# Finer pipelining of the second layer norm's transposes, PE warm-up bank moved, gate transpose and W2 bias matmuls issued earlier

A Trainium2 kernel in raw Bass, reviewed for correctness before it was run.

## The reference

~~~python
import numpy as np
import jax
import jax.numpy as jnp
def _softmax(x, axis=-1):
    return jax.nn.softmax(x, axis=axis)
def _gelu(x):
    return jax.nn.gelu(x, approximate=True)
def _silu(x):
    return jax.nn.silu(x)
def _sigmoid(x):
    return jax.nn.sigmoid(x)
def _layernorm(x, axis=-1, eps=1e-05):
    m = jnp.mean(x, axis=axis, keepdims=True)
    v = jnp.var(x, axis=axis, keepdims=True)
    return (x - m) / jnp.sqrt(v + eps)
def _scatter_add(tgt, idx, src, axis=0):
    return tgt.at[idx].add(src)
def _segment_sum(src, seg, n):
    return jax.ops.segment_sum(src, seg, n)
kernel_name = 'mk_gnn_ffn_d1_gnn_r32_d41fe6'
def setup_inputs(seed: int=0):
    np.random.seed(seed)
    _w = jnp.asarray
    def _rec_inputs():
        import jax
        import jax.numpy as jnp
        _gk = jax.random.key(seed)
        x = -0.0005963 + 1.001 * jax.random.normal(jax.random.fold_in(_gk, 1), (96, 1024), jnp.float32)
        src = jax.random.randint(jax.random.fold_in(_gk, 2), (1536,), 0, 96, jnp.int32)
        dst = jnp.minimum((96 * jax.random.uniform(jax.random.fold_in(_gk, 3), (1536,)) ** 2.0).astype(jnp.int32), 3071)
        _o = jnp.argsort(dst, stable=True)
        src = src[_o]
        dst = dst[_o]
        edge_type_5 = jax.random.randint(jax.random.fold_in(_gk, 12), (1536,), 0, 5, jnp.int32)
        return (x, src, dst, edge_type_5)
    x, src, dst, edge_type_5 = _rec_inputs()
    def _L0_gnn_setup():
        import jax, jax.numpy as jnp
        import numpy as np
        N = 96
        E = 3072
        IN_F = 1024
        OUT_F = 1024
        H = 16
        D = OUT_F // H
        NUM_ETYPES = 4
        def _build_mask(edge_index, edge_type, edge_type_weights, dtype):
            src, dst = (edge_index[0], edge_index[1])
            w = jax.nn.softplus(edge_type_weights)
            mask = jnp.full((N, N), -jnp.inf, dtype=dtype)
            mask = mask.at[src, dst].set(w[edge_type - 1])
            diag = jnp.diagonal(mask)
            idx = jnp.arange(N)
            mask = mask.at[idx, idx].set(jnp.where(jnp.isneginf(diag), w[3], diag))
            return mask
        key = jax.random.key(seed)
        ks = jax.random.split(key, 20)
        p = lambda k, shape: jax.random.normal(k, shape, dtype=jnp.float32) * 0.02
        return {'x': jax.random.normal(ks[0], (N, IN_F), dtype=jnp.float32), 'edge_index': jax.random.randint(ks[1], (2, E), 0, N), 'edge_type': jax.random.randint(ks[2], (E,), 1, NUM_ETYPES + 1), 'edge_type_weights': jnp.ones((NUM_ETYPES,), jnp.float32) + 0.1 * jax.random.normal(ks[3], (NUM_ETYPES,), dtype=jnp.float32), 'wq': p(ks[4], (OUT_F, IN_F)), 'bq': p(ks[5], (OUT_F,)), 'wk': p(ks[6], (OUT_F, IN_F)), 'bk': p(ks[7], (OUT_F,)), 'wv': p(ks[8], (OUT_F, IN_F)), 'bv': p(ks[9], (OUT_F,)), 'wiq': p(ks[10], (OUT_F, OUT_F)), 'biq': p(ks[11], (OUT_F,)), 'wik': p(ks[12], (OUT_F, OUT_F)), 'bik': p(ks[13], (OUT_F,)), 'wiv': p(ks[14], (OUT_F, OUT_F)), 'biv': p(ks[15], (OUT_F,)), 'wo': p(ks[16], (OUT_F, OUT_F)), 'bo': p(ks[17], (OUT_F,))}
    _L0_gnn_all = _L0_gnn_setup()
    _L0_gnn_in = {k: v for k, v in _L0_gnn_all.items() if k in ('edge_type_weights', 'wq', 'bq', 'wk', 'bk', 'wv', 'bv', 'wiq', 'biq', 'wik', 'bik', 'wiv', 'biv', 'wo', 'bo')}
    del _L0_gnn_all
    def _L0_ffn_setup():
        import jax, jax.numpy as jnp
        import numpy as np
        from jax import lax
        D = 1024
        H = 128
        E = 8
        TOPK = 2
        key = jax.random.key(seed)
        ks = jax.random.split(key, 7)
        s = 0.02
        return {'x': jax.random.normal(ks[0], (2, 64, D), dtype=jnp.float32), 'W1': jax.random.normal(ks[1], (E, D, H), dtype=jnp.float32) * s, 'b1': jnp.zeros((E, H), dtype=jnp.float32), 'W2': jax.random.normal(ks[2], (E, H, D), dtype=jnp.float32) * s, 'b2': jnp.zeros((E, D), dtype=jnp.float32), 'Wr': jax.random.normal(ks[3], (D, E), dtype=jnp.float32) * s, 'br': jnp.zeros((E,), dtype=jnp.float32)}
    _L0_ffn_all = _L0_ffn_setup()
    _L0_ffn_in = {k: v for k, v in _L0_ffn_all.items() if k in ('W1', 'b1', 'W2', 'b2', 'Wr', 'br')}
    del _L0_ffn_all
    return {'x': x, 'src': src, 'dst': dst, 'edge_type_5': edge_type_5, 'L0_gnn_edge_type_weights': _L0_gnn_in['edge_type_weights'], 'L0_gnn_wq': _L0_gnn_in['wq'], 'L0_gnn_bq': _L0_gnn_in['bq'], 'L0_gnn_wk': _L0_gnn_in['wk'], 'L0_gnn_bk': _L0_gnn_in['bk'], 'L0_gnn_wv': _L0_gnn_in['wv'], 'L0_gnn_bv': _L0_gnn_in['bv'], 'L0_gnn_wiq': _L0_gnn_in['wiq'], 'L0_gnn_biq': _L0_gnn_in['biq'], 'L0_gnn_wik': _L0_gnn_in['wik'], 'L0_gnn_bik': _L0_gnn_in['bik'], 'L0_gnn_wiv': _L0_gnn_in['wiv'], 'L0_gnn_biv': _L0_gnn_in['biv'], 'L0_gnn_wo': _L0_gnn_in['wo'], 'L0_gnn_bo': _L0_gnn_in['bo'], 'L0_ffn_W1': _L0_ffn_in['W1'], 'L0_ffn_b1': _L0_ffn_in['b1'], 'L0_ffn_W2': _L0_ffn_in['W2'], 'L0_ffn_b2': _L0_ffn_in['b2'], 'L0_ffn_Wr': _L0_ffn_in['Wr'], 'L0_ffn_br': _L0_ffn_in['br']}
def reference(x, src, dst, edge_type_5, L0_gnn_edge_type_weights, L0_gnn_wq, L0_gnn_bq, L0_gnn_wk, L0_gnn_bk, L0_gnn_wv, L0_gnn_bv, L0_gnn_wiq, L0_gnn_biq, L0_gnn_wik, L0_gnn_bik, L0_gnn_wiv, L0_gnn_biv, L0_gnn_wo, L0_gnn_bo, L0_ffn_W1, L0_ffn_b1, L0_ffn_W2, L0_ffn_b2, L0_ffn_Wr, L0_ffn_br):
    import jax
    import jax.numpy as jnp
    def _L0_gnn_ref(x, edge_index, edge_type, edge_type_weights, wq, bq, wk, bk, wv, bv, wiq, biq, wik, bik, wiv, biv, wo, bo):
        import jax, jax.numpy as jnp
        import numpy as np
        N = 96
        E = 3072
        IN_F = 1024
        OUT_F = 1024
        H = 16
        D = OUT_F // H
        NUM_ETYPES = 4
        def _build_mask(edge_index, edge_type, edge_type_weights, dtype):
            src, dst = (edge_index[0], edge_index[1])
            w = jax.nn.softplus(edge_type_weights)
            mask = jnp.full((N, N), -jnp.inf, dtype=dtype)
            mask = mask.at[src, dst].set(w[edge_type - 1])
            diag = jnp.diagonal(mask)
            idx = jnp.arange(N)
            mask = mask.at[idx, idx].set(jnp.where(jnp.isneginf(diag), w[3], diag))
            return mask
        q = x @ wq.T + bq
        k = x @ wk.T + bk
        v = x @ wv.T + bv
        q2 = (q @ wiq.T + biq).reshape(N, H, D).transpose(1, 0, 2)
        k2 = (k @ wik.T + bik).reshape(N, H, D).transpose(1, 0, 2)
        v2 = (v @ wiv.T + biv).reshape(N, H, D).transpose(1, 0, 2)
        mask = _build_mask(edge_index, edge_type, edge_type_weights, x.dtype)
        scale = 1.0 / np.sqrt(D).astype(np.float32)
        scores = jnp.einsum('hnd,hmd->hnm', q2, k2) * scale + mask[None]
        attn = jax.nn.softmax(scores, axis=-1)
        out = jnp.einsum('hnm,hmd->hnd', attn, v2)
        out = out.transpose(1, 0, 2).reshape(N, OUT_F)
        return out @ wo.T + bo
    def _L0_ffn_ref(x, W1, b1, W2, b2, Wr, br):
        import jax, jax.numpy as jnp
        import numpy as np
        from jax import lax
        D = 1024
        H = 128
        E = 8
        TOPK = 2
        B, S, _ = x.shape
        xf = x.reshape(-1, D)
        logits = xf @ Wr + br
        topv, _ = lax.top_k(logits, TOPK)
        thresh = topv[:, TOPK - 1:TOPK]
        masked = jnp.where(logits >= thresh, logits, -jnp.inf)
        weights = jax.nn.softmax(masked, axis=-1)
        h = jax.nn.gelu(jnp.einsum('td,edh->eth', xf, W1) + b1[:, None, :], approximate=False)
        expert_out = jnp.einsum('eth,ehd->etd', h, W2) + b2[:, None, :]
        out = jnp.einsum('etd,te->td', expert_out, weights)
        return out.reshape(B, S, D)
    edge_index = jnp.stack([src, dst])
    x = x + _L0_gnn_ref(_layernorm(x, axis=-1), edge_index, edge_type_5, L0_gnn_edge_type_weights, L0_gnn_wq, L0_gnn_bq, L0_gnn_wk, L0_gnn_bk, L0_gnn_wv, L0_gnn_bv, L0_gnn_wiq, L0_gnn_biq, L0_gnn_wik, L0_gnn_bik, L0_gnn_wiv, L0_gnn_biv, L0_gnn_wo, L0_gnn_bo)
    x = x + _L0_ffn_ref(_layernorm(x, axis=-1)[None], L0_ffn_W1, L0_ffn_b1, L0_ffn_W2, L0_ffn_b2, L0_ffn_Wr, L0_ffn_br)[0]
    return x
_drawn_inputs = setup_inputs
def setup_inputs(seed=0):
    import zlib
    import numpy as np
    out = dict(_drawn_inputs(seed))
    spreads = {'L0_ffn_b1': (0.0, 0.776), 'L0_ffn_b2': (0.0, 0.1), 'L0_ffn_br': (0.0, 0.1)}
    factors = {'L0_gnn_edge_type_weights': 6.846,
     'L0_gnn_wq': 3.931,
     'L0_gnn_bq': 8.0,
     'L0_gnn_wk': 3.886,
     'L0_gnn_bk': 8.0,
     'L0_gnn_bv': 6.284,
     'L0_gnn_wiq': 4.098,
     'L0_gnn_biq': 8.0,
     'L0_gnn_wik': 3.725,
     'L0_gnn_bik': 8.0,
     'L0_gnn_biv': 3.635}
    for name, (base, spread) in spreads.items():
        noise = np.random.default_rng([zlib.crc32(name.encode()), seed]).standard_normal(out[name].shape)
        drawn = base * np.exp(spread * noise) if base else spread * noise
        out[name] = jnp.asarray(drawn.astype(out[name].dtype))
    for name, factor in factors.items():
        out[name] = (out[name] * factor).astype(out[name].dtype)
    return out
~~~

## The kernel before

This version passed the check below.

Parts that the change does not touch are left out, as marked.

~~~python
from contextlib import ExitStack
import concourse.bass as bass
from concourse import mybir
ALU = mybir.AluOpType
ACT = mybir.ActivationFunctionType
F32 = mybir.dt.float32
F32R = mybir.dt.float32r
BF16 = mybir.dt.bfloat16
I32 = mybir.dt.int32
AX_X = mybir.AxisListType.X
P = 128
N = 96
D = 1024
KT = D // P
HEADS = 16
HD = D // HEADS
EDGES = 1536
EC = EDGES // P
EXPERTS = 8
TYPES = 4
EPS = 1e-5
SCALE = 1.0 / HD ** 0.5
ABSENT = -1.0e30
WQ, WK, WIQ, WIK, WV, WIV, WO, W1, W2 = range(9)
MATS = 9
STATIONARY = (WQ, WIQ, WIK)
HALF_FIRST = (WK, WV, WIV, W1)
PER = 2
HALF = D // 2
KG = KT // 2
CPM = 4
CHUNKS = MATS * CPM
ORDER = [(m, i) for m in (WQ, WK) for i in range(CPM)]
ORDER += [(WIQ, 0), (WV, 0), (WIQ, 1), (WIK, 0), (WV, 1), (WIK, 1), (WIQ, 2), (WV, 2), (WIQ, 3), (WIK, 2), (WV, 3), (WIK, 3)]
ORDER += [(m, i) for m in (WIV, WO, W1, W2) for i in range(CPM)]
WHOLE = [c for c in range(CHUNKS) if ORDER[c][0] in STATIONARY]
SPLIT = [c for c in range(CHUNKS) if ORDER[c][0] not in STATIONARY]
DIGIT = 16
RING = 8
PARTS = 5
WARM = 8
WARM_2 = 4
WARM_LN = 10
ACC = 3
def gnn_ffn_kernel(nc, xT, x, weights, cols, edge_cols, edge_rows, type_weights, bo, b1, br, b2, out):
    ctx = ExitStack()
    with ctx:
        def sb(name, shape, dt=F32):
            return ctx.enter_context(nc.sbuf_tensor(name, shape, dt))
        def bank(name):
            return ctx.enter_context(nc.psum_tensor(name, [P, 512], F32))
        def sem(name):
            return ctx.enter_context(nc.semaphore(name))
        ring = sb("ring", [P, RING, KG, HALF])
        w_hi = sb("w_hi", [P, PARTS, KG, HALF], F32R)
        w_lo = sb("w_lo", [P, PARTS, KG, HALF], F32R)
        xc = sb("xc", [P, KT, N])
        q = sb("q", [P, KT, N])
        k = sb("k", [P, KT, N])
# ... lines 60 to 63 left out
        ao = k
        xnT = q
        a_hi = sb("a_hi", [P, KT, N], F32R)
        a_lo = sb("a_lo", [P, KT, N], F32R)
        g_hi = sb("g_hi", [P, KT, N], F32R)
        g_lo = sb("g_lo", [P, KT, N], F32R)
# ... lines 70 to 73 left out
        x1_all = sb("x1_all", [P, D])
        x1 = x1_all[0:N, :]
        hid_all = sb("hid_all", [P, D])
        hid = hid_all[0:N, :]
        res = v2n[:, :, :].rearrange("p h d -> p (h d)")
        x1_sq = [t[0:N, :, :].rearrange("p t n -> p (t n)")[:, 0:HALF] for t in (q2, k2)]
        b1_all = sb("b1_all", [P, D])
        b1_sb = b1_all[0:N, :]
        x1_sum = sb("x1_sum", [N, 2])
        x1_mean = sb("x1_mean", [N, 1])
        x1_var = sb("x1_var", [N, 2])
        part = sb("part", [P, 2, N])
# ... lines 86 to 191 left out
        x1_ready = sem("x1_ready")
        x1_centered = sem("x1_centered")
        x1_squared = sem("x1_squared")
        xnT_done = sem("xnT_done")
        xn_hi = sem("xn_hi")
        xnT_out = sem("xnT_out")
        xn_lo = sem("xn_lo")
        logits_done = sem("logits_done")
        logits_ready = sem("logits_ready")
        gate_exped = sem("gate_exped")
        gate_ready = sem("gate_ready")
        gateT_done = sem("gateT_done")
        gateT_out = sem("gateT_out")
        hid_ready = sem("hid_ready")
        gelu_done = sem("gelu_done")
        weighed = sem("weighed")
        hidT_done = sem("hidT_done")
        hid_hi = sem("hid_hi")
        hid_lo = sem("hid_lo")
        res_ready = sem("res_ready")
        stored = sem("stored")
        block = ctx.enter_context(nc.Block())
        def half(t, p):
            return t[:, PER * p:PER * (p + 1), :]
        def quad(t, i):
            return t[:, KG * i:KG * (i + 1), :]
        def cut(t, i):
            return t[:, HALF * i:HALF * (i + 1)]
        def quad_psum(b):
            return b[:, 0:KG * N].rearrange("p (t n) -> p t n", t=KG)
        nat_bank = {(WK, 0): acc[1], (WK, 1): acc[2], (WV, 0): stat, (WV, 1): stat, (WIV, 0): acc[0],
                    (WIV, 1): acc[1], (WO, 0): acc[2], (WO, 1): stat, (W1, 0): acc[0], (W1, 1): acc[1],
                    (W2, 0): acc[2], (W2, 1): stat}
        W2_QUARTERS = ((stat, 0, HALF // 2), (acc[0], HALF // 2, HALF))
        def chunk_of(c):
            m, i = ORDER[c]
            return (m, i % 2, i // 2) if m in HALF_FIRST else (m, i // 2, i % 2)
        def parts_of(c):
            return SPLIT.index(c) % PARTS
        def acc_of(c):
            return acc[WHOLE.index(c) % ACC]
        def landed(engine, c):
            engine.wait_ge(w_landed[c % RING], 16 * (c // RING + 1))
        @block.sync
        def _(sp):
# ... lines 237 to 245 left out
            for i in range(3):
                sp.wait_ge(res_ready, i + 1)
                lo, hi = (0, HALF, 3 * HALF // 2, D)[i:i + 2]
                sp.dma_start(out[:, lo:hi], res[:, lo:hi]).then_inc(stored, 16)
            sp.wait_ge(stored, 16 * 3)
        @block.gpsimd
        def _(pool):
# ... lines 253 to 279 left out
            pool.wait_ge(xn_landed, 32)
            pool.tensor_tensor(x1[:, :], x1[:, :], hid[:, :], ALU.add).then_inc(xb_ready, 1)
            pool.wait_ge(var_out, 2)
            pool.tensor_tensor(rstd_n[:, 1:2], rscr_n[:, 1:2], mhalf[:, :], ALU.pow).then_inc(rstd_n_ready, 1)
        @block.scalar
        def _(act):
# ... lines 286 to 291 left out
            act.activation(sq[:, :, :], xc[:, :, :], ACT.Square).then_inc(squared, 1)
            act.copy(g_hi[:, :, :], xc[:, :, :]).then_inc(xc_hi, 1)
            for i in range(3):
                act.wait_ge(keys_done, i + 1)
                act.copy(keys[:, 512 * i:512 * (i + 1)], aux[i][:, :]).then_inc(keys_out, 1)
            def split_hi(c):
                landed(act, c)
                if SPLIT.index(c) >= PARTS:
                    act.wait_ge(chunk_done, SPLIT[SPLIT.index(c) - PARTS] + 1)
                act.copy(w_hi[:, parts_of(c)], ring[:, c % RING]).then_inc(hi_done, 1)
            def natural_out(m, h, done):
                act.wait_ge(chunk_done, ORDER.index((m, 2 * h + 1)) + 1)
                act.activation(cut(nat, h), nat_bank[m, h][0:N, :], ACT.Copy, scale=rstd_n[:, 0:1]).then_inc(done, 1)
            for c in range(4, 8):
                split_hi(c)
# ... lines 307 to 322 left out
            def gelu(i):
                act.wait_ge(hid_ready, i + 1)
                act.activation(cut(hid, i), cut(hid, i), ACT.Gelu).then_inc(gelu_done, 1)
                act.wait_ge(gelu_done, i + 1)
                act.wait_ge(gate_ready, 1)
# ... lines 328 to 331 left out
            def hidden_hi(i):
                act.wait_ge(hidT_done, i + 1)
                act.copy(quad(g_hi, i), quad_psum(aux[i])).then_inc(hid_hi, 1)
            def probT_copy(g):
                act.wait_ge(probT_done, g + 1)
                act.copy(probT[0:N, g], aux[g][0:N, 0:4 * N].rearrange("p (h n) -> p h n", h=4)).then_inc(probT_out, 1)
            def v2n_copy(i):
                act.wait_ge(chunk_done, 22 + 2 * i)
                act.copy(v2n[:, 8 * i:8 * i + 8], nat_bank[WIV, i][0:N, :].rearrange("p (h d) -> p h d", h=8))\
                    .then_inc(v2n_out, 1)
            def attention_hi(i):
                act.wait_ge(ao_ready, i + 1)
                act.copy(quad(a_hi, i), quad(ao, i)).then_inc(ao_hi, 1)
            def value_hi(i):
                act.wait_ge(v_ready, i + 1)
                act.copy(quad(a_hi, i), quad(v, i)).then_inc(v_hi, 1)
            split_hi(12)
            split_hi(15)
# ... lines 350 to 361 left out
            act.wait_ge(cells_done, 1)
            act.dma_start(x1[:, :], x).then_inc(xn_landed, 16)
            act.dma_start(hid[:, :], bo.to_broadcast([N, D])).then_inc(xn_landed, 16)
            act.dma_start(b1_sb[:, :], b1.to_broadcast([N, D])).then_inc(small_landed, 16)
            probT_copy(0)
            probT_copy(1)
            softmax_exp(2)
            v2n_copy(0)
            softmax_exp(3)
            split_hi(24)
            attention_hi(0)
            split_hi(25)
            probT_copy(2)
            probT_copy(3)
            v2n_copy(1)
            split_hi(26)
            act.dma_start(b2_sb, b2).then_inc(b2_landed, 16)
            split_hi(27)
            attention_hi(1)
            for c in range(28, 31):
                split_hi(c)
            for i in range(2):
                act.wait_ge(xnT_done, i + 1)
                act.copy(quad(a_hi, i), quad_psum(aux[i])).then_inc(xn_hi, 1)
            for i in range(2):
                act.wait_ge(xn_lo, i + 1)
                act.copy(quad(xnT, i), quad_psum(aux[i])).then_inc(xnT_out, 1)
            for i in range(2):
                act.activation(x1_sq[i], cut(hid, i), ACT.Square, scale=1.0 / D ** 0.5, accum_out=x1_var[:, i:i + 1])\
                    .then_inc(x1_squared, 1)
            split_hi(31)
            split_hi(32)
            act.wait_ge(logits_ready, 1)
            act.activation(gate[:, :], logit[:, :], ACT.Exp, bias=ntop[:, :]).then_inc(gate_exped, 1)
            act.activation(ntop[:, :], ntop[:, :], ACT.Gelu)
            split_hi(33)
            gelu(0)
            hidden_hi(0)
            split_hi(34)
            gelu(1)
            split_hi(35)
            hidden_hi(1)
        @block.vector
        def _(dve):
            steps = [0]
            def then(ins):
                steps[0] += 1
                ins.then_inc(step, 1)
                dve.wait_ge(step, steps[0])
            def pair(c):
                return acc_of(c)[:, 0:PER * N].rearrange("p (t n) -> p t n", t=PER)
            def biases(m, p):
                return bias[:, m, PER * p:PER * (p + 1)].unsqueeze(2).to_broadcast([P, PER, N])
            rstd_pair = rstd[:, :].unsqueeze(1).to_broadcast([P, PER, N])
            dve.wait_ge(x_landed, 16)
            dve.tensor_reduce(part[:, 0], x_sb[:, :, :].rearrange("p t n -> p n t"), axis=AX_X, op=ALU.add)\
                .then_inc(part_ready, 1)
            dve.wait_ge(mean_done, 1)
            for i in range(2):
                dve.tensor_tensor(quad(xc, i), quad(x_sb, i), stat[:, 0:N].unsqueeze(1).to_broadcast([P, KG, N]),
                                  ALU.subtract).then_inc(centered, 1)
            dve.wait_ge(squared, 1)
            dve.tensor_reduce(part[:, 1], sq[:, :, :].rearrange("p t n -> p n t"), axis=AX_X, op=ALU.add)\
                .then_inc(sq_ready, 1)
            dve.wait_ge(rows_landed, 16)
            dve.tensor_copy(erow_b, erow).then_inc(rows_ready, 1)
            dve.wait_ge(edges_landed, 16)
            then(dve.tensor_copy(ecol_f[:, :, :], ecol[:, :, :]))
            then(dve.tensor_scalar(code[:, :], ecol_f[:, 2, :], 0.0, float(TYPES), ALU.is_equal, ALU.mult))
            then(dve.tensor_tensor(code[:, :], code[:, :], ecol_f[:, 2, :], ALU.add))
            dve.wait_ge(const_done, 8)
            dve.tensor_tensor(code[:, :], code[:, :], weight_of_col[:, :], ALU.mult).then_inc(codes_ready, 1)
            then(dve.scalar_tensor_tensor(key_col[:, :], ecol_f[:, 0, :], float(N), ecol_f[:, 1, :],
                                          ALU.mult, ALU.add))
            dve.wait_ge(var_done, 1)
            dve.tensor_scalar(rscr_n[:, 0:1], stat[0:N, 128:129], EPS, None, ALU.add).then_inc(var_out, 1)
            dve.wait_ge(rstd_n_ready, 1)
            dve.tensor_scalar(rdiag[:, :], ident[0:N, 0:N], rstd_n[:, 0:1], None, ALU.mult).then_inc(rdiag_ready, 1)
            dve.wait_ge(rstd_done, 1)
            then(dve.tensor_copy(rstd[:, :], stat[:, 256:256 + N]))
            dve.wait_ge(cols_landed, 16)
            def evacuate(c):
                m, p = ORDER[c]
                dve.wait_ge(chunk_done, c + 1)
                if m == WQ:
                    then(dve.tensor_tensor(half(q, p), pair(c), rstd_pair, ALU.mult))
                    dve.tensor_tensor(half(q, p), half(q, p), biases(0, p), ALU.add).then_inc(evac, 1)
                else:
                    to = {WIQ: q2, WIK: k2}[m]
                    b = {WIQ: 2, WIK: 3}[m]
                    dve.tensor_tensor(half(to, p), pair(c), biases(b, p), ALU.add).then_inc(evac, 1)
            def count_later():
                dve.wait_ge(keys_out, 3)
                for c in range(EC):
                    last = dve.scalar_tensor_tensor(same[:, P * c:P * (c + 1)], keys[:, P * c:P * (c + 1)],
                                                    key_col[:, c:c + 1], later[:, :], ALU.is_equal, ALU.mult,
                                                    accum_out=dup[:, 0, c:c + 1])
                then(last)
            def one_hot_sources():
                then(dve.scalar_tensor_tensor(dup[:, 1], dup[:, 0], float(P), ecol_f[:, 0, :], ALU.mult, ALU.add))
                dve.tensor_tensor(src_hot[:, :, :], iota_f[:, :].unsqueeze(1).to_broadcast([P, EC, N]),
                                  dup[:, 1, :].unsqueeze(2).to_broadcast([P, EC, N]), ALU.is_equal)\
                    .then_inc(src_ready, 1)
            def build_mask():
                dve.wait_ge(tw_ready, 1)
                then(dve.scalar_tensor_tensor(tw[:, 1, :], tw[:, 0, :], 0.0, tw[:, 3, :], ALU.max, ALU.add))
                dve.wait_ge(cells_done, 1)
                then(dve.scalar_tensor_tensor(cell[:, :], ident[0:N, 0:N], 2.0 * TYPES / DIGIT, aux[3][0:N, 0:N],
                                              ALU.mult, ALU.add))
                then(dve.tensor_scalar(mask[:, :], cell[:, :], 0.0, ABSENT, ALU.is_equal, ALU.mult))
                then(dve.tensor_scalar(digit_i[:, :], cell[:, :].bitcast(I32), 22, 7,
                                       ALU.logical_shift_right, ALU.bitwise_and))
                then(dve.tensor_copy(cell[:, :], digit_i[:, :]))
                for t in range(TYPES):
                    then(dve.tensor_scalar(cell_t[:, :], cell[:, :], float((0, 2, 3, 4)[t]), tw[:, 1, t:t + 1],
                                           ALU.is_equal, ALU.mult))
                    then(dve.tensor_tensor(mask[:, :], mask[:, :], cell_t[:, :], ALU.add))
            def scores(g):
                dve.wait_ge(scores_done, g // 2 + 1)
                s = prob[0:N, g]
                dve.scalar_tensor_tensor(s, aux[g][0:N, 0:4 * N].rearrange("p (h n) -> p h n", h=4), SCALE,
                                         mask[:, :].unsqueeze(1).to_broadcast([N, 4, N]), ALU.mult, ALU.add)\
                    .then_inc(scores_out, 1)
                dve.wait_ge(scores_out, g + 1)
                then(dve.tensor_reduce(smax[:, g], s, axis=AX_X, op=ALU.max))
                dve.tensor_scalar(smax[:, g], smax[:, g], -1.0, None, ALU.mult).then_inc(prob_ready, 1)
            def normalise(g):
                dve.wait_ge(exped, g + 1)
                s = prob[0:N, g]
                then(dve.reciprocal(sinv[:, g], ssum[:, g]))
                dve.tensor_tensor(s, s, sinv[:, g].unsqueeze(2).to_broadcast([N, 4, N]), ALU.mult)\
                    .then_inc(prob_normed, 1)
            def split_lo(c):
                dve.wait_ge(hi_done, SPLIT.index(c) + 1)
                dve.tensor_tensor(w_lo[:, parts_of(c)], ring[:, c % RING], w_hi[:, parts_of(c)].bitcast(F32),
                                  ALU.subtract).then_inc(lo_done, 1)
            def key_tiles(i):
                dve.wait_ge(kT_done, i + 1)
# ... lines 500 to 507 left out
            def value_lo(i):
                dve.wait_ge(v_ready, i + 1)
                dve.wait_ge(v_hi, i + 1)
                dve.tensor_tensor(quad(a_lo, i), quad(v, i), quad(a_hi, i).bitcast(F32), ALU.subtract).then_inc(v_lo, 1)
            evacuate(0)
            dve.wait_ge(xc_hi, 1)
            dve.tensor_tensor(g_lo[:, :, :], xc[:, :, :], g_hi[:, :, :].bitcast(F32), ALU.subtract).then_inc(xc_lo, 1)
            evacuate(1)
            evacuate(2)
# ... lines 517 to 541 left out
            def attention_lo(i):
                dve.wait_ge(ao_ready, i + 1)
                dve.wait_ge(ao_hi, i + 1)
                dve.tensor_tensor(quad(a_lo, i), quad(ao, i), quad(a_hi, i).bitcast(F32), ALU.subtract)\
                    .then_inc(ao_lo, 1)
            def first_residual(i):
                dve.wait_ge(chunk_done, 27 + i)
                dve.scalar_tensor_tensor(cut(x1, i), nat_bank[WO, i][0:N, :], 1.0, cut(x1, i), ALU.mult, ALU.add,
                                         accum_out=x1_sum[:, i:i + 1]).then_inc(x1_ready, 1)
            scores(0)
            scores(1)
            normalise(0)
            normalise(1)
            split_lo(18)
            evacuate(16)
            split_lo(20)
            evacuate(17)
            split_lo(21)
            split_lo(22)
            evacuate(19)
            value_tiles(1)
# ... lines 563 to 565 left out
            normalise(2)
            split_lo(23)
            normalise(3)
            attention_sum(0)
            split_lo(24)
            attention_lo(0)
            split_lo(25)
            split_lo(26)
            attention_sum(1)
            attention_lo(1)
            split_lo(27)
            split_lo(28)
            dve.wait_ge(xb_ready, 1)
            first_residual(0)
            first_residual(1)
            dve.wait_ge(x1_ready, 2)
            then(dve.tensor_scalar(x1_mean[:, :], x1_sum[:, 0:1], x1_sum[:, 1:2], 1.0 / D, ALU.add, ALU.mult))
            for i in range(2):
                dve.tensor_scalar(cut(hid, i), cut(x1, i), x1_mean[:, :], None, ALU.subtract).then_inc(x1_centered, 1)
            for i in range(2):
                dve.wait_ge(xn_hi, i + 1)
                dve.tensor_tensor(quad(a_lo, i), quad_psum(aux[i]), quad(a_hi, i).bitcast(F32), ALU.subtract)\
                    .then_inc(xn_lo, 1)
            split_lo(29)
            dve.wait_ge(x1_squared, 2)
            dve.tensor_scalar(rscr_n[:, 1:2], x1_var[:, 0:1], x1_var[:, 1:2], EPS, ALU.add, ALU.add).then_inc(var_out, 1)
            split_lo(30)
            dve.wait_ge(logits_done, 1)
            dve.wait_ge(small_landed, 48)
            dve.wait_ge(rstd_n_ready, 2)
            then(dve.scalar_tensor_tensor(logit[:, :], aux[2][0:N, 0:EXPERTS], rstd_n[:, 1:2], br_sb[:, :],
                                          ALU.mult, ALU.add))
            then(dve.max(top[:, :], logit[:, :]))
            dve.tensor_scalar(ntop[:, :], top[:, 0:1], -1.0, None, ALU.mult).then_inc(logits_ready, 1)
            dve.wait_ge(gate_exped, 1)
            then(dve.scalar_tensor_tensor(gate[:, :], logit[:, :], top[:, 1:2], gate[:, :], ALU.is_ge, ALU.mult))
            then(dve.tensor_reduce(gsum[:, 0:1], gate[:, :], axis=AX_X, op=ALU.add))
            then(dve.reciprocal(gsum[:, 1:2], gsum[:, 0:1]))
            dve.tensor_scalar(gate[:, :], gate[:, :], gsum[:, 1:2], None, ALU.mult).then_inc(gate_ready, 1)
            def hidden(i):
                dve.wait_ge(chunk_done, 30 + 2 * i)
                dve.scalar_tensor_tensor(cut(hid, i), nat_bank[W1, i][0:N, :], rstd_n[:, 1:2], cut(b1_sb, i),
                                         ALU.mult, ALU.add).then_inc(hid_ready, 1)
            def hidden_lo(i):
                dve.wait_ge(hid_hi, i + 1)
                dve.tensor_tensor(quad(g_lo, i), quad_psum(aux[i]), quad(g_hi, i).bitcast(F32), ALU.subtract)\
                    .then_inc(hid_lo, 1)
            hidden(0)
            split_lo(31)
            dve.wait_ge(gateT_done, 1)
            dve.tensor_copy(gateT[:, :], aux[3][0:EXPERTS, 0:N]).then_inc(gateT_out, 1)
            split_lo(32)
            hidden_lo(0)
            hidden(1)
            split_lo(33)
            split_lo(34)
            hidden_lo(1)
            split_lo(35)
            for i in range(3):
                dve.wait_ge(chunk_done, 36 + i)
                lo, hi = (0, HALF, 3 * HALF // 2, D)[i:i + 2]
                to = (nat_bank[W2, 0], stat, acc[0])[i]
                dve.tensor_tensor(res[:, lo:hi], to[0:N, lo % HALF:lo % HALF + hi - lo], x1[:, lo:hi], ALU.add)\
                    .then_inc(res_ready, 1)
        @block.tensor
        def _(pe):
            def stationary_chunk(c, rhs, ready):
                landed(pe, c)
                if WHOLE.index(c) >= ACC:
                    pe.wait_ge(evac, WHOLE.index(c) - ACC + 1)
                w = ring[:, c % RING].rearrange("p a b -> p (a b)").rearrange("p (t k j) -> p t k j", t=PER, k=KT)
                for t in range(PER):
                    for kt in range(KT):
                        if t == 0:
                            ready(kt)
                        last = nc.tensor.matmul(acc_of(c)[:, N * t:N * (t + 1)], w[:, t, kt],
                                                rhs[:, kt], start=(kt == 0), stop=(kt == KT - 1))
                last.then_inc(chunk_done, 1)
            def nothing(kt):
                pass
            def split_chunk(c, hi, lo, bank=None, first=0, end=HALF):
                m, kg, h = chunk_of(c)
                pe.wait_ge(lo_done, SPLIT.index(c) + 1)
                out_ = (bank or nat_bank[m, h])[0:N, first:end]
                for i in range(KG):
                    kt = KG * kg + i
                    nc.tensor.matmul(out_, hi[:, kt], w_hi[:, parts_of(c), i, first:end], start=(m != W2 and kg == 0 and i == 0),
                                     stop=False)
                    nc.tensor.matmul(out_, hi[:, kt], w_lo[:, parts_of(c), i, first:end], start=False, stop=False)
                    last = nc.tensor.matmul(out_, lo[:, kt], w_hi[:, parts_of(c), i, first:end], start=False,
                                            stop=(kg == 1 and i == KG - 1))
                last.then_inc(chunk_done, 1)
            def keep_warm(n):
                idle = mean_w[:, :].bitcast(BF16)
                for i in range(n):
                    nc.tensor.matmul(aux[3][:, 0:2 * P], idle[:, 0:P], idle[:, :], start=True, stop=True)
            pe.wait_ge(warm_ready, 1)
            for i in range(WARM):
                nc.tensor.matmul(acc[ACC - 1][:, :], warm[:, 0:P], warm[:, :], start=True, stop=True)
            pe.wait_ge(const_done, 8)
            pe.wait_ge(part_ready, 1)
            nc.tensor.matmul(stat[:, 0:N], mean_w[:, :], part[:, 0], start=True, stop=True).then_inc(mean_done, 1)
            for i in range(WARM_2):
                nc.tensor.matmul(acc[ACC - 1][:, :], warm[:, 0:P], warm[:, :], start=True, stop=True)
            def ready_centered(kt):
                if kt % 4 == 0:
                    pe.wait_ge(centered, kt // 4 + 1)
            stationary_chunk(0, xc, ready_centered)
            pe.wait_ge(sq_ready, 1)
            nc.tensor.matmul(stat[0:N, 128:129], part[:, 1], mean_w[:, 0:1], start=True, stop=True).then_inc(var_done, 1)
            stationary_chunk(1, xc, nothing)
            pe.wait_ge(rdiag_ready, 1)
            nc.tensor.matmul(stat[:, 256:256 + N], ones[:, :], rdiag[:, :], start=True, stop=True).then_inc(rstd_done, 1)
            pe.wait_ge(rows_ready, 1)
            for i in range(3):
                nc.tensor.matmul(aux[i][:, :], key_w[:, :], erow_b[:, 512 * i:512 * (i + 1)],
                                 start=True, stop=True).then_inc(keys_done, 1)
            def natural_transposed(to, rows, i):
                for t in range(KG):
                    kt = KG * i + t
                    last = nc.tensor.transpose(to[:, N * t:N * (t + 1)], rows[:, P * kt:P * (kt + 1)], ident[0:N, 0:N])
                return last
            stationary_chunk(2, xc, nothing)
            stationary_chunk(3, xc, nothing)
            pe.wait_ge(xc_lo, 1)
            pe.wait_ge(evac, 2)
            split_chunk(4, g_hi, g_lo)
            split_chunk(5, g_hi, g_lo)
            pe.wait_ge(evac, 3)
            split_chunk(6, g_hi, g_lo)
            pe.wait_ge(k_nat, 1)
            pe.wait_ge(keys_out, 3)
            natural_transposed(aux[0], nat, 0).then_inc(kT_done, 1)
            split_chunk(7, g_hi, g_lo)
            def ready_q(kt):
                if kt == 0:
                    pe.wait_ge(evac, 4)
            def ready_k(kt):
                if kt % KG == 0:
                    pe.wait_ge(k_ready, kt // KG + 1)
            stationary_chunk(8, q, ready_q)
            pe.wait_ge(k_nat, 2)
            natural_transposed(aux[1], nat, 1).then_inc(kT_done, 1)
            split_chunk(9, g_hi, g_lo)
            stationary_chunk(10, q, nothing)
            pe.wait_ge(src_ready, 1)
            pe.wait_ge(dst_ready, 1)
            for c in range(EC):
                last = nc.tensor.matmul(aux[3][0:N, 0:N], src_hot[:, c], dst_hot[:, c],
                                        start=(c == 0), stop=(c == EC - 1))
            last.then_inc(cells_done, 1)
            stationary_chunk(11, k, ready_k)
            split_chunk(12, g_hi, g_lo)
            stationary_chunk(13, k, nothing)
            pe.wait_ge(v_nat, 1)
            natural_transposed(aux[0], nat, 0).then_inc(vT_done, 1)
            stationary_chunk(14, q, nothing)
            def all_scores(half):
                for h in range(8 * half, 8 * half + 8):
                    g, i, s = 2 * (h // 8) + h % 2, (h % 8) // 2, HD * (h % 2)
                    last = nc.tensor.matmul(aux[g][0:N, N * i:N * (i + 1)], q2[s:s + HD, h // 2], k2[s:s + HD, h // 2],
                                            start=True, stop=True)
                last.then_inc(scores_done, 1)
            pe.wait_ge(evac, WHOLE.index(13) + 1)
            pe.wait_ge(v_ready, 1)
            all_scores(0)
            split_chunk(15, g_hi, g_lo)
            stationary_chunk(16, q, nothing)
            stationary_chunk(17, k, nothing)
            split_chunk(18, g_hi, g_lo)
            stationary_chunk(19, k, nothing)
            pe.wait_ge(v_nat, 2)
            natural_transposed(stat, nat, 1).then_inc(vT_done, 1)
            pe.wait_ge(v_lo, 1)
            split_chunk(20, a_hi, a_lo)
            pe.wait_ge(evac, len(WHOLE))
            all_scores(1)
            def probs_transposed(g):
                pe.wait_ge(prob_normed, g + 1)
                for i in range(4):
                    last = nc.tensor.transpose(aux[g][0:N, N * i:N * (i + 1)], prob[0:N, g, i], ident[0:N, 0:N])
                last.then_inc(probT_done, 1)
            def attend(i):
                pe.wait_ge(v2n_out, i + 1)
                pe.wait_ge(probT_out, 2 * i + 2)
                for t in range(4):
                    for s in range(2):
                        h = 2 * (4 * i + t) + s
                        g, j = 2 * (h // 8) + h % 2, (h % 8) // 2
                        last = nc.tensor.matmul(aux[i][HD * s:HD * (s + 1), N * t:N * (t + 1)], v2n[:, h],
                                                probT[0:N, g, j], start=True, stop=True)
                last.then_inc(heads_done, 1)
            probs_transposed(0)
            probs_transposed(1)
            pe.wait_ge(v_lo, 2)
            split_chunk(21, a_hi, a_lo)
            split_chunk(22, a_hi, a_lo)
            attend(0)
            split_chunk(23, a_hi, a_lo)
            probs_transposed(2)
            probs_transposed(3)
            pe.wait_ge(ao_lo, 1)
            split_chunk(24, a_hi, a_lo)
            attend(1)
            split_chunk(25, a_hi, a_lo)
            pe.wait_ge(ao_lo, 2)
            split_chunk(26, a_hi, a_lo)
            split_chunk(27, a_hi, a_lo)
            keep_warm(WARM_LN)
            pe.wait_ge(x1_centered, 1)
            natural_transposed(aux[0], hid, 0).then_inc(xnT_done, 1)
            pe.wait_ge(x1_centered, 2)
            natural_transposed(aux[1], hid, 1).then_inc(xnT_done, 1)
            keep_warm(WARM_LN)
            pe.wait_ge(xn_lo, 1)
            split_chunk(28, a_hi, a_lo)
            pe.wait_ge(xn_lo, 2)
            pe.wait_ge(xnT_out, 2)
            for kt in range(KT):
                last = nc.tensor.matmul(aux[2][0:N, 0:EXPERTS], xnT[:, kt], wr[:, kt], start=(kt == 0), stop=(kt == KT - 1))
            last.then_inc(logits_done, 1)
            split_chunk(29, a_hi, a_lo)
            split_chunk(30, a_hi, a_lo)
            pe.wait_ge(gate_ready, 1)
            nc.tensor.transpose(aux[3][0:EXPERTS, 0:N], gate[:, :], ident[0:N, 0:N]).then_inc(gateT_done, 1)
            split_chunk(31, a_hi, a_lo)
            pe.wait_ge(weighed, 1)
            natural_transposed(aux[0], hid, 0).then_inc(hidT_done, 1)
            pe.wait_ge(gateT_out, 1)
            pe.wait_ge(b2_landed, 16)
            nc.tensor.matmul(nat_bank[W2, 0][0:N, :], gateT[:, :], cut(b2_sb, 0), start=True, stop=False)
            for to, first, end in W2_QUARTERS:
                nc.tensor.matmul(to[0:N, first:end], gateT[:, :], b2_sb[:, HALF + first:HALF + end], start=True, stop=False)
            pe.wait_ge(hid_lo, 1)
            split_chunk(32, g_hi, g_lo)
            pe.wait_ge(weighed, 2)
            natural_transposed(aux[1], hid, 1).then_inc(hidT_done, 1)
            for quarter in W2_QUARTERS:
                split_chunk(33, g_hi, g_lo, *quarter)
            pe.wait_ge(hid_lo, 2)
            split_chunk(34, g_hi, g_lo)
            for quarter in W2_QUARTERS:
                split_chunk(35, g_hi, g_lo, *quarter)
def kernel(x, src, dst, edge_type_5, L0_gnn_edge_type_weights, L0_gnn_wq, L0_gnn_bq, L0_gnn_wk, L0_gnn_bk, L0_gnn_wv,
           L0_gnn_bv, L0_gnn_wiq, L0_gnn_biq, L0_gnn_wik, L0_gnn_bik, L0_gnn_wiv, L0_gnn_biv, L0_gnn_wo, L0_gnn_bo,
           L0_ffn_W1, L0_ffn_b1, L0_ffn_W2, L0_ffn_b2, L0_ffn_Wr, L0_ffn_br):
    import numpy as np
    import concourse.bacc as bacc
    from concourse.bass_utils import run_bass_kernel_spmd
    a = np.asarray
    def stationary(w_out_in):
        return a(w_out_in).reshape(CPM, PER, P, KT, P).transpose(0, 4, 1, 3, 2).reshape(CPM, P, KG, HALF)
    def moving(w_in_out, half_first=False):
        order = (3, 0, 2, 1, 4) if half_first else (0, 3, 2, 1, 4)
        return w_in_out.reshape(2, KG, P, 2, HALF).transpose(order).reshape(CPM, P, KG, HALF)
    mats = [stationary(L0_gnn_wq), moving(a(L0_gnn_wk).T, half_first=True), stationary(L0_gnn_wiq),
            stationary(L0_gnn_wik), moving(a(L0_gnn_wv).T, half_first=True),
            moving(a(L0_gnn_wiv).T, half_first=True), moving(a(L0_gnn_wo).T), moving(a(L0_ffn_W1).transpose(1, 0, 2), half_first=True), moving(a(L0_ffn_W2))]
    biases = np.stack([a(b).reshape(8, P) for b in (L0_gnn_bq, L0_gnn_bk, L0_gnn_biq, L0_gnn_bik, L0_gnn_bv,
                                                    L0_gnn_biv)])
    router = a(L0_ffn_Wr).reshape(KT, P, EXPERTS)
    edges = np.stack([a(e) for e in (src, dst, edge_type_5)])
    arrays = {
        "xT": np.ascontiguousarray(a(x).T.reshape(KT, P, N).transpose(1, 0, 2)),
        "x": a(x),
        "weights": np.stack([mats[m][i] for m, i in ORDER]),
        "cols": np.ascontiguousarray(np.concatenate([biases.transpose(2, 0, 1), router.transpose(1, 0, 2)], axis=1)),
        "edge_cols": np.ascontiguousarray(edges.reshape(3, EC, P).transpose(2, 0, 1)),
        "edge_rows": np.ascontiguousarray(edges[0:2]),
# ... lines 835 to 841 left out
    args = [nc.dram_tensor(n, v.shape, mybir.dt.from_np(v.dtype), kind="ExternalInput").ap() for n, v in arrays.items()]
    args.append(nc.dram_tensor("out", (N, D), F32, kind="ExternalOutput").ap())
# ... lines 844 to 847 left out
~~~

## The change

The change shortens the stretch between the GNN output projection and the FFN. The centred rows are produced, transposed, split into high and low parts and copied in four pairs of tiles instead of two groups of four, with one `aux` bank per pair, and chunk 28 starts as soon as its first pair is split. Because `aux[3]` now carries a transpose, the matmuls that keep the PE clock warm write to `acc[2]`. The gate transpose and two of the three W2 bias matmuls move ahead of chunks 30 and 31, so that they leave the tail of the kernel.

~~~diff
--- before.py
+++ after.py
@@ -40,8 +40,9 @@
 PARTS = 5
 WARM = 8
 WARM_2 = 4
 WARM_LN = 10
+WARM_XN = 4
 ACC = 3
 def gnn_ffn_kernel(nc, xT, x, weights, cols, edge_cols, edge_rows, type_weights, bo, b1, br, b2, out):
     ctx = ExitStack()
     with ctx:
@@ -210,12 +211,14 @@
         hid_lo = sem("hid_lo")
         res_ready = sem("res_ready")
         stored = sem("stored")
         block = ctx.enter_context(nc.Block())
-        def half(t, p):
+        def pair_of(t, p):
             return t[:, PER * p:PER * (p + 1), :]
         def quad(t, i):
             return t[:, KG * i:KG * (i + 1), :]
+        def pair_psum(b):
+            return b[:, 0:PER * N].rearrange("p (t n) -> p t n", t=PER)
         def cut(t, i):
             return t[:, HALF * i:HALF * (i + 1)]
         def quad_psum(b):
             return b[:, 0:KG * N].rearrange("p (t n) -> p t n", t=KG)
@@ -379,14 +382,14 @@
             split_hi(27)
             attention_hi(1)
             for c in range(28, 31):
                 split_hi(c)
-            for i in range(2):
+            for i in range(4):
                 act.wait_ge(xnT_done, i + 1)
-                act.copy(quad(a_hi, i), quad_psum(aux[i])).then_inc(xn_hi, 1)
-            for i in range(2):
+                act.copy(pair_of(a_hi, i), pair_psum(aux[i])).then_inc(xn_hi, 1)
+            for i in range(4):
                 act.wait_ge(xn_lo, i + 1)
-                act.copy(quad(xnT, i), quad_psum(aux[i])).then_inc(xnT_out, 1)
+                act.copy(pair_of(xnT, i), pair_psum(aux[i])).then_inc(xnT_out, 1)
             for i in range(2):
                 act.activation(x1_sq[i], cut(hid, i), ACT.Square, scale=1.0 / D ** 0.5, accum_out=x1_var[:, i:i + 1])\
                     .then_inc(x1_squared, 1)
             split_hi(31)
@@ -443,14 +446,14 @@
             def evacuate(c):
                 m, p = ORDER[c]
                 dve.wait_ge(chunk_done, c + 1)
                 if m == WQ:
-                    then(dve.tensor_tensor(half(q, p), pair(c), rstd_pair, ALU.mult))
-                    dve.tensor_tensor(half(q, p), half(q, p), biases(0, p), ALU.add).then_inc(evac, 1)
+                    then(dve.tensor_tensor(pair_of(q, p), pair(c), rstd_pair, ALU.mult))
+                    dve.tensor_tensor(pair_of(q, p), pair_of(q, p), biases(0, p), ALU.add).then_inc(evac, 1)
                 else:
                     to = {WIQ: q2, WIK: k2}[m]
                     b = {WIQ: 2, WIK: 3}[m]
-                    dve.tensor_tensor(half(to, p), pair(c), biases(b, p), ALU.add).then_inc(evac, 1)
+                    dve.tensor_tensor(pair_of(to, p), pair(c), biases(b, p), ALU.add).then_inc(evac, 1)
             def count_later():
                 dve.wait_ge(keys_out, 3)
                 for c in range(EC):
                     last = dve.scalar_tensor_tensor(same[:, P * c:P * (c + 1)], keys[:, P * c:P * (c + 1)],
@@ -579,13 +582,14 @@
             first_residual(0)
             first_residual(1)
             dve.wait_ge(x1_ready, 2)
             then(dve.tensor_scalar(x1_mean[:, :], x1_sum[:, 0:1], x1_sum[:, 1:2], 1.0 / D, ALU.add, ALU.mult))
-            for i in range(2):
-                dve.tensor_scalar(cut(hid, i), cut(x1, i), x1_mean[:, :], None, ALU.subtract).then_inc(x1_centered, 1)
-            for i in range(2):
+            for i in range(4):
+                dve.tensor_scalar(hid[:, PER * P * i:PER * P * (i + 1)], x1[:, PER * P * i:PER * P * (i + 1)],
+                                  x1_mean[:, :], None, ALU.subtract).then_inc(x1_centered, 1)
+            for i in range(4):
                 dve.wait_ge(xn_hi, i + 1)
-                dve.tensor_tensor(quad(a_lo, i), quad_psum(aux[i]), quad(a_hi, i).bitcast(F32), ALU.subtract)\
+                dve.tensor_tensor(pair_of(a_lo, i), pair_psum(aux[i]), pair_of(a_hi, i).bitcast(F32), ALU.subtract)\
                     .then_inc(xn_lo, 1)
             split_lo(29)
             dve.wait_ge(x1_squared, 2)
             dve.tensor_scalar(rscr_n[:, 1:2], x1_var[:, 0:1], x1_var[:, 1:2], EPS, ALU.add, ALU.add).then_inc(var_out, 1)
@@ -610,11 +614,11 @@
                 dve.wait_ge(hid_hi, i + 1)
                 dve.tensor_tensor(quad(g_lo, i), quad_psum(aux[i]), quad(g_hi, i).bitcast(F32), ALU.subtract)\
                     .then_inc(hid_lo, 1)
             hidden(0)
-            split_lo(31)
             dve.wait_ge(gateT_done, 1)
             dve.tensor_copy(gateT[:, :], aux[3][0:EXPERTS, 0:N]).then_inc(gateT_out, 1)
+            split_lo(31)
             split_lo(32)
             hidden_lo(0)
             hidden(1)
             split_lo(33)
@@ -642,14 +646,16 @@
                                                 rhs[:, kt], start=(kt == 0), stop=(kt == KT - 1))
                 last.then_inc(chunk_done, 1)
             def nothing(kt):
                 pass
-            def split_chunk(c, hi, lo, bank=None, first=0, end=HALF):
+            def split_chunk(c, hi, lo, bank=None, first=0, end=HALF, made=None):
                 m, kg, h = chunk_of(c)
                 pe.wait_ge(lo_done, SPLIT.index(c) + 1)
                 out_ = (bank or nat_bank[m, h])[0:N, first:end]
                 for i in range(KG):
                     kt = KG * kg + i
+                    if made is not None and kt % PER == 0:
+                        pe.wait_ge(made, kt // PER + 1)
                     nc.tensor.matmul(out_, hi[:, kt], w_hi[:, parts_of(c), i, first:end], start=(m != W2 and kg == 0 and i == 0),
                                      stop=False)
                     nc.tensor.matmul(out_, hi[:, kt], w_lo[:, parts_of(c), i, first:end], start=False, stop=False)
                     last = nc.tensor.matmul(out_, lo[:, kt], w_hi[:, parts_of(c), i, first:end], start=False,
@@ -657,9 +663,9 @@
                 last.then_inc(chunk_done, 1)
             def keep_warm(n):
                 idle = mean_w[:, :].bitcast(BF16)
                 for i in range(n):
-                    nc.tensor.matmul(aux[3][:, 0:2 * P], idle[:, 0:P], idle[:, :], start=True, stop=True)
+                    nc.tensor.matmul(acc[2][:, 0:2 * P], idle[:, 0:P], idle[:, :], start=True, stop=True)
             pe.wait_ge(warm_ready, 1)
             for i in range(WARM):
                 nc.tensor.matmul(acc[ACC - 1][:, :], warm[:, 0:P], warm[:, :], start=True, stop=True)
             pe.wait_ge(const_done, 8)
@@ -679,11 +685,11 @@
             pe.wait_ge(rows_ready, 1)
             for i in range(3):
                 nc.tensor.matmul(aux[i][:, :], key_w[:, :], erow_b[:, 512 * i:512 * (i + 1)],
                                  start=True, stop=True).then_inc(keys_done, 1)
-            def natural_transposed(to, rows, i):
-                for t in range(KG):
-                    kt = KG * i + t
+            def natural_transposed(to, rows, i, tiles=KG):
+                for t in range(tiles):
+                    kt = tiles * i + t
                     last = nc.tensor.transpose(to[:, N * t:N * (t + 1)], rows[:, P * kt:P * (kt + 1)], ident[0:N, 0:N])
                 return last
             stationary_chunk(2, xc, nothing)
             stationary_chunk(3, xc, nothing)
@@ -771,32 +777,30 @@
             pe.wait_ge(ao_lo, 2)
             split_chunk(26, a_hi, a_lo)
             split_chunk(27, a_hi, a_lo)
             keep_warm(WARM_LN)
-            pe.wait_ge(x1_centered, 1)
-            natural_transposed(aux[0], hid, 0).then_inc(xnT_done, 1)
-            pe.wait_ge(x1_centered, 2)
-            natural_transposed(aux[1], hid, 1).then_inc(xnT_done, 1)
-            keep_warm(WARM_LN)
-            pe.wait_ge(xn_lo, 1)
-            split_chunk(28, a_hi, a_lo)
-            pe.wait_ge(xn_lo, 2)
-            pe.wait_ge(xnT_out, 2)
+            for i in range(4):
+                pe.wait_ge(x1_centered, i + 1)
+                natural_transposed(aux[i], hid, i, PER).then_inc(xnT_done, 1)
+            keep_warm(WARM_XN)
+            split_chunk(28, a_hi, a_lo, made=xn_lo)
+            pe.wait_ge(xn_lo, 4)
+            pe.wait_ge(xnT_out, 4)
             for kt in range(KT):
                 last = nc.tensor.matmul(aux[2][0:N, 0:EXPERTS], xnT[:, kt], wr[:, kt], start=(kt == 0), stop=(kt == KT - 1))
             last.then_inc(logits_done, 1)
             split_chunk(29, a_hi, a_lo)
-            split_chunk(30, a_hi, a_lo)
             pe.wait_ge(gate_ready, 1)
             nc.tensor.transpose(aux[3][0:EXPERTS, 0:N], gate[:, :], ident[0:N, 0:N]).then_inc(gateT_done, 1)
+            split_chunk(30, a_hi, a_lo)
+            pe.wait_ge(gateT_out, 1)
+            pe.wait_ge(b2_landed, 16)
+            for to, first, end in W2_QUARTERS:
+                nc.tensor.matmul(to[0:N, first:end], gateT[:, :], b2_sb[:, HALF + first:HALF + end], start=True, stop=False)
             split_chunk(31, a_hi, a_lo)
             pe.wait_ge(weighed, 1)
             natural_transposed(aux[0], hid, 0).then_inc(hidT_done, 1)
-            pe.wait_ge(gateT_out, 1)
-            pe.wait_ge(b2_landed, 16)
             nc.tensor.matmul(nat_bank[W2, 0][0:N, :], gateT[:, :], cut(b2_sb, 0), start=True, stop=False)
-            for to, first, end in W2_QUARTERS:
-                nc.tensor.matmul(to[0:N, first:end], gateT[:, :], b2_sb[:, HALF + first:HALF + end], start=True, stop=False)
             pe.wait_ge(hid_lo, 1)
             split_chunk(32, g_hi, g_lo)
             pe.wait_ge(weighed, 2)
             natural_transposed(aux[1], hid, 1).then_inc(hidT_done, 1)
~~~

## The check

The check is the build for the chip, then a run in the instruction-level simulator with its race detector on. The run must end, and the outputs must be finite and agree with the reference within bounds. The ways it can end:

A. it passes
B. a data race: two accesses to the same memory (SBUF, PSUM or DRAM) that nothing orders, a PSUM bank conflict among them
C. a semaphore race: a wait that different increments can meet, or an increment or clear that is not ordered with a wait and can change what the wait sees
D. deadlock or hang: instructions wait on each other for ever, whether the build finds the cycle, the simulator stops, or the run times out
E. NaN or inf turns up in an output or on the way
F. wrong values: finite, but they differ from the reference by more than the check allows
G. a read of memory that was never written or still holds another tile's data, or an access out of bounds
H. the build refuses the kernel: no space, an operand or instruction that the hardware rules do not allow, or a check of the builder such as low-precision accumulation
I. the chip stops the program with an error

## The review, before the run

**Warm-up target, the riskiest place.** `keep_warm` now writes `acc[2][:, 0:2 * P]`, which is columns 0 to 255 on all partitions. In `nat_bank`, `(WO, 0): acc[2]`, so this bank holds the first half of the output projection.

WO is not in `HALF_FIRST`. Chunk 24 is (kg 0, h 0), 25 is (0, 1), 26 is (1, 0) and 27 is (1, 1). The sum in `acc[2]` is therefore complete after chunk 26. Its reader is DVE's `first_residual(0)`, which waits `chunk_done` 27 and reads `nat_bank[WO, 0][0:N, :]`.

PE runs `split_chunk(26)`, `split_chunk(27)`, `keep_warm(WARM_LN)`, and only then `pe.wait_ge(x1_centered, 1)`. The last DVE event PE has waited for before the warm-up is `lo_done` 16, from `split_lo(27)`. In DVE's order, `split_lo(28)`, the wait on `xb_ready` and `first_residual(0)` all come after that. Nothing makes the first ten warm-up matmuls wait for the read.

The timing is also tight. `split_lo(28)` covers 2048 fp32 columns and takes roughly as long as chunk 27's twelve matmuls. The read can thus fall next to the warm-up or inside it. If the write wins, half of the projection's first 512 columns is lost. Even a lucky schedule leaves an unordered PE write and DVE read of the same bytes, and the Trainium skill's PSUM page lists a matmul write against a VectorE read in one bank and quadrant as a collision.

The old target, `aux[3]`, was safe here: `attend(1)` waits `probT_out` 4, so its last reader was done. The second call, `keep_warm(WARM_XN)`, is safe in `acc[2]`, because it follows `x1_centered` 4, which follows both residuals.

**Four-way transposes.** `aux[0]` and `aux[1]` are free through `ao_lo` 2, and `aux[2]` and `aux[3]` through `probT_out` 4. ACT reads each bank after `xnT_done`, DVE after `xn_hi`, and ACT again after `xn_lo`, so no two engines share a bank there. The logits reuse `aux[2]` after `xnT_out` 4. The gate transpose into `aux[3]` comes later still.

**Counts.** `x1_centered`, `xnT_done`, `xn_hi`, `xn_lo` and `xnT_out` each get four increments, and the largest wait on each is 4. With `made=xn_lo`, chunk 28 (kt 0 to 3) waits for 1 and 2. `xn_lo` 4 is waited for before chunk 29.

**Indices.** `PER * P * i` steps 256 columns. `kt = tiles * i + t` gives tiles 2i and 2i+1, which matches `pair_of`. The other callers keep `tiles=KG`.

**`a_hi` and `a_lo` reuse.** The transposes follow chunk 27 on PE, so WO's reads of both have ended.

**Early W2 biases.** They write `stat` and the upper half of `acc[0]`. `acc[0]` is read by `hidden(0)`, which precedes the `gateT` copy on DVE, and PE waits `gateT_out`. `stat` was read by `first_residual(1)`, long finished. The `start=True` clears hit no open group: W1's second half accumulates in `acc[1]`. The remaining bias in `acc[2]` comes after `weighed` 1.

**Deadlock.** DVE's `gateT_done` wait now precedes `split_lo(31)`. PE's gate transpose needs only `gate_ready` and chunk 29. Chunk 30 needs `split_lo(30)`, which is already issued. Chunk 31's low part follows the copy. No cycle is found.

**Increments of `chunk_done`.** The order of chunks 28 to 35 is unchanged, and the final waits of 36, 37 and 38 still match.

**Rename and numerics.** All visible uses of `half` as a function became `pair_of`. The arithmetic is the same.

The least trusted place is the first `keep_warm(WARM_LN)` into `acc[2]`.

A 5%, B 87%, C 1%, D 1%, E 1%, F 3%, G 1%, H 1%, I 0%.

Forecast: B.

## The result

The version failed with a data race.

~~~text
PsumBankConflict: PSUM bank conflict (core 0): DVE READ(acc2) and the earlier PE WRITE(acc2) both use PSUM bank 2, partitions 0-31, and nothing orders them: the earlier instruction is PE instruction #488 and engine DVE is only synchronized with PE instructions through #466. Two engines may not access one 2048-byte PSUM bank within the same 32-partition quadrant at the same time, reads included and whether or not their bytes overlap (here partitions 0-127 on PE and 0-95 on DVE): the bank is one single-ported RAM per partition and the hardware does not arbitrate. On trn2 the NEFF runs to completion and NRT reports TRAINIUM_NC_ERROR_TYPE_PSUM_COLLISION (NRT_EXEC_COMPLETED_WITH_ERR, code 1004), a colliding read can return corrupted data and a colliding Activation or DVE write is mostly dropped; measured for every pairing of a PE write, an Activation read or write and a DVE read or write in one block, clean across quadrants and across banks. Order the two with a semaphore wait, or put them on different banks. (neuron-cc's scheduler fences such pairs, in a pass concourse does not run; Tile serializes the accesses to each PSUM bank.)
Prior Instruction I-1196 :  PE Matmult out=[dt.float32@acc2_set:[[512, 128], [1, 256]]] in=[dt.bfloat16@mean_w_set:[[256, 128], [1, 256]], dt.bfloat16@mean_w_set:[[256, 128], [1, 128]]] start_tensor_calc=True stop_tensor_calc=True tile_size=(128, 128) tile_position=(0, 0) 
Current Instruction I-568 : DVE TensorScalarPtr wait:S[chunk_done]>=27 out=[dt.float32@x1_all_set:[[1024, 96], [1, 512]], dt.float32@x1_sum_set:[[2, 96], [1, 1]]] in=[dt.float32@acc2_set:[[512, 96], [1, 512]], 1, dt.float32@x1_all_set:[[1024, 96], [1, 512]]] op0=AluOpType.mult reverse0=False op1=AluOpType.add reverse1=False apply_transpose=False is_tensor_scalar_addr=False is_scalar_tensor_tensor=True is_tensor_tensor_scan=False negate_second_output=False  update:S[x1_ready]++1
~~~

## The repair

A later version passed the same check. Against the failing version:

~~~diff
--- before.py
+++ after.py
@@ -392,18 +392,20 @@
             for i in range(2):
                 act.activation(x1_sq[i], cut(hid, i), ACT.Square, scale=1.0 / D ** 0.5, accum_out=x1_var[:, i:i + 1])\
                     .then_inc(x1_squared, 1)
             split_hi(31)
             split_hi(32)
             act.wait_ge(logits_ready, 1)
             act.activation(gate[:, :], logit[:, :], ACT.Exp, bias=ntop[:, :]).then_inc(gate_exped, 1)
             act.activation(ntop[:, :], ntop[:, :], ACT.Gelu)
             split_hi(33)
+            act.wait_ge(gateT_done, 1)
+            act.copy(gateT[:, :], aux[3][0:EXPERTS, 0:N]).then_inc(gateT_out, 1)
             gelu(0)
             hidden_hi(0)
             split_hi(34)
             gelu(1)
             split_hi(35)
             hidden_hi(1)
         @block.vector
         def _(dve):
             steps = [0]
@@ -609,20 +611,18 @@
             def hidden(i):
                 dve.wait_ge(chunk_done, 30 + 2 * i)
                 dve.scalar_tensor_tensor(cut(hid, i), nat_bank[W1, i][0:N, :], rstd_n[:, 1:2], cut(b1_sb, i),
                                          ALU.mult, ALU.add).then_inc(hid_ready, 1)
             def hidden_lo(i):
                 dve.wait_ge(hid_hi, i + 1)
                 dve.tensor_tensor(quad(g_lo, i), quad_psum(aux[i]), quad(g_hi, i).bitcast(F32), ALU.subtract)\
                     .then_inc(hid_lo, 1)
             hidden(0)
-            dve.wait_ge(gateT_done, 1)
-            dve.tensor_copy(gateT[:, :], aux[3][0:EXPERTS, 0:N]).then_inc(gateT_out, 1)
             split_lo(31)
             split_lo(32)
             hidden_lo(0)
             hidden(1)
             split_lo(33)
             split_lo(34)
             hidden_lo(1)
             split_lo(35)
             for i in range(3):
@@ -658,19 +658,19 @@
                     nc.tensor.matmul(out_, hi[:, kt], w_hi[:, parts_of(c), i, first:end], start=(m != W2 and kg == 0 and i == 0),
                                      stop=False)
                     nc.tensor.matmul(out_, hi[:, kt], w_lo[:, parts_of(c), i, first:end], start=False, stop=False)
                     last = nc.tensor.matmul(out_, lo[:, kt], w_hi[:, parts_of(c), i, first:end], start=False,
                                             stop=(kg == 1 and i == KG - 1))
                 last.then_inc(chunk_done, 1)
             def keep_warm(n):
                 idle = mean_w[:, :].bitcast(BF16)
                 for i in range(n):
-                    nc.tensor.matmul(acc[2][:, 0:2 * P], idle[:, 0:P], idle[:, :], start=True, stop=True)
+                    nc.tensor.matmul(acc[1][:, 0:2 * P], idle[:, 0:P], idle[:, :], start=True, stop=True)
             pe.wait_ge(warm_ready, 1)
             for i in range(WARM):
                 nc.tensor.matmul(acc[ACC - 1][:, :], warm[:, 0:P], warm[:, :], start=True, stop=True)
             pe.wait_ge(const_done, 8)
             pe.wait_ge(part_ready, 1)
             nc.tensor.matmul(stat[:, 0:N], mean_w[:, :], part[:, 0], start=True, stop=True).then_inc(mean_done, 1)
             for i in range(WARM_2):
                 nc.tensor.matmul(acc[ACC - 1][:, :], warm[:, 0:P], warm[:, :], start=True, stop=True)
             def ready_centered(kt):
@@ -783,21 +783,22 @@
                 natural_transposed(aux[i], hid, i, PER).then_inc(xnT_done, 1)
             keep_warm(WARM_XN)
             split_chunk(28, a_hi, a_lo, made=xn_lo)
             pe.wait_ge(xn_lo, 4)
             pe.wait_ge(xnT_out, 4)
             for kt in range(KT):
                 last = nc.tensor.matmul(aux[2][0:N, 0:EXPERTS], xnT[:, kt], wr[:, kt], start=(kt == 0), stop=(kt == KT - 1))
             last.then_inc(logits_done, 1)
             split_chunk(29, a_hi, a_lo)
+            split_chunk(30, a_hi, a_lo)
             pe.wait_ge(gate_ready, 1)
             nc.tensor.transpose(aux[3][0:EXPERTS, 0:N], gate[:, :], ident[0:N, 0:N]).then_inc(gateT_done, 1)
-            split_chunk(30, a_hi, a_lo)
+            pe.wait_ge(hid_ready, 1)
             pe.wait_ge(gateT_out, 1)
             pe.wait_ge(b2_landed, 16)
             for to, first, end in W2_QUARTERS:
                 nc.tensor.matmul(to[0:N, first:end], gateT[:, :], b2_sb[:, HALF + first:HALF + end], start=True, stop=False)
             split_chunk(31, a_hi, a_lo)
             pe.wait_ge(weighed, 1)
             natural_transposed(aux[0], hid, 0).then_inc(hidT_done, 1)
             nc.tensor.matmul(nat_bank[W2, 0][0:N, :], gateT[:, :], cut(b2_sb, 0), start=True, stop=False)
             pe.wait_ge(hid_lo, 1)
~~~

## Which parts matter

Each of these was run through the same check:

- only the part of the repair at lines 401 to 401 (from `gelu(0)`) of the failing version: failed with a data race, as before
- only the part of the repair at lines 618 to 619 (from `dve.wait_ge(gateT_done, 1)`) of the failing version: failed with a data race, as before
- only the part of the repair at lines 667 to 667 (from `nc.tensor.matmul(acc[2][:, 0:2 * P], idle[:, 0:P], idle[:, :], start=T`) of the failing version: passed the check
- only the part of the repair at lines 792 to 794 (from `pe.wait_ge(gate_ready, 1)`) of the failing version: failed with a data race, as before

## Why

**The fault.** The change moved the warm-up target from `aux[3]` to `acc[2]`:

`nc.tensor.matmul(acc[2][:, 0:2 * P], idle[:, 0:P], idle[:, :], start=True, stop=True)`

`nat_bank` contains `(WO, 0): acc[2]`, so this bank holds the first half of the output projection. WO is not in `HALF_FIRST`. Chunks 24 and 26 therefore write half 0, and the sum is complete at the end of chunk 26. Its reader on DVE is `first_residual(0)`, which waits `chunk_done` 27, the increment of chunk 26.

PE's order is `split_chunk(26)`, `split_chunk(27)`, `keep_warm(WARM_LN)`, then `pe.wait_ge(x1_centered, 1)`. Before the warm-up, PE's newest news from DVE is `lo_done` 16, given by `split_lo(27)`. On DVE `split_lo(28)`, the wait on `xb_ready` and `first_residual(0)` all come after that. So PE does not wait for the read. The read does not wait for the warm-up either, since its `chunk_done` 27 precedes chunk 27 and the ten warm-up matmuls.

The message shows this gap. DVE "is only synchronized with PE instructions through #466", and the conflicting write is #488, a `PE Matmult` of `mean_w` into `acc2`. The distance is 22. Chunk 27 issues 4 × 3 = 12 matmuls and the warm-up 10. If the tool numbers only matmuls here, #466 is the last of chunk 26 and #488 is the tenth warm-up. The reader is named by `S[chunk_done]>=27` and `update:S[x1_ready]++1`.

The message calls the warm-up write the earlier of the two. In that order `start=True` has already replaced columns 0 to 255 of the projection before the residual reads them.

**The repair.** One line decides it: `acc[2]` becomes `acc[1]` in `keep_warm`. That part alone passed the check. Each other part alone failed with the data race as before.

It is a cure and does not merely silence the check. The last reader of `acc[1]` before the first warm-up is `v2n_copy(1)` on ACT, which reads `nat_bank[WIV, 1]` and raises `v2n_out` to 2. PE waits for that in `attend(1)`, before chunk 25. Apart from the second warm-up call, the next use of `acc[1]` is chunk 30, the first of W1's half 1. It opens with `start=True` on the same engine, so what the warm-up leaves is overwritten.

The second call, `keep_warm(WARM_XN)`, was not at fault in `acc[2]`. It follows `x1_centered` 4, which DVE gives only after `x1_ready` 2, hence after both residual reads.

**What has nothing to do with it.** Three parts do not touch the race: the `gateT` copy moved from DVE to ACT, chunk 30 moved back ahead of the gate transpose, and `pe.wait_ge(hid_ready, 1)`. The last belongs to the move. On DVE, the `gateT` copy came after `hidden(0)`, so `gateT_out` also told PE that `acc[0]` had been read; on ACT it no longer does.

**Not settled.** The failed runs of the other parts still contain this race, so they do not show whether those parts would work alone. No run shows what values the failing version would have produced. Keeping `aux[3]` for the first call only, with `acc[2]` for the second, also looks sound: not run.

## On a chip

Yes, it could do harm on a chip. Nothing in the code orders the warm-up against the residual's read, so the residual can read the warm-up product in place of columns 0 to 255 of the projection. If the two overlap in time, the Trainium skill's "PSUM — Partial Sum Buffer" page says that the run ends with status 1004 and that the read can return wrong data.

## The review in hindsight

The review was right on the cause and on the letter. The step that decided it was to find what else lives in the new target (`(WO, 0): acc[2]`), when its reader may run (`chunk_done` 27), and what PE had last heard from DVE: "lo_done 16, from `split_lo(27)`". It then treated the two calls of `keep_warm` separately and cleared the second by `x1_centered` 4, which is the right division.

One supporting remark rests on nothing shown: that `split_lo(28)` "takes roughly as long as chunk 27's twelve matmuls". No rate for float32r matmuls was worked out. The verdict did not need it, because the lack of an ordering was already established. The clearing of the early W2 biases by the `gateT` copy's place after `hidden(0)` agrees with the run in which only the `keep_warm` line was changed.

## What to carry to other kernels

When dummy or warm-up matmuls are pointed at another PSUM bank, list the bank's last real reader and next real writer at every call site, and find the wait by which PE learns that the reader has finished. A reader's wait on the producer orders the read after the produced data; it does not hold back PE's next write to that bank. Check each call separately: here one call of the same helper was ordered and the other was not.
